# A change to a kernel

A Trainium2 kernel in raw Bass. Each change is traced through the code before it is run; then its result is given, and at the end why.

## The inputs

From the reference program:

~~~python
kernel_name = 'mk_flamingo_gated_d4_seqx_r8_5826b3'
~~~

The reference program's inputs, by name, type and shape:

~~~text
x: float32 [16, 128, 128]
ctx_1024: float32 [16, 128, 128]
mask_BxS2_bf0: bool [16, 128]
mask_1_bf1: bool [1]
g_xattn: float32 [4]
g_ffn: float32 [4]
L0_xattn_Wq: float32 [128, 1024]
L0_xattn_Wk: float32 [128, 1024]
L0_xattn_Wv: float32 [128, 1024]
L0_xattn_Wo: float32 [1024, 128]
L0_xattn_bo: float32 [128]
L0_ffn_cn_w1: float32 [128, 128]
L0_ffn_cn_b1: float32 [128]
L0_ffn_cn_w2: float32 [128, 64]
L0_ffn_cn_b2: float32 [64]
L0_ffn_cn_w3: float32 [64, 32]
L0_ffn_cn_b3: float32 [32]
L0_ffn_cn_w4: float32 [32, 1]
L0_ffn_cn_b4: float32 [1]
L0_ffn_gc_w1: float32 [128, 64]
L0_ffn_gc_b1: float32 [64]
L0_ffn_gc_w2: float32 [64, 32]
L0_ffn_gc_b2: float32 [32]
L0_ffn_gc_w3: float32 [32, 1]
L0_ffn_gc_b3: float32 [1]
L0_ffn_adaptive_range: float32 [1]
L1_xattn_Wv: float32 [128, 128]
L1_xattn_bv: float32 [128]
L1_xattn_Wk: float32 [128, 128]
L1_xattn_bk: float32 [128]
L1_xattn_Wq: float32 [128, 128]
L1_xattn_bq: float32 [128]
L1_xattn_Wo: float32 [128, 128]
L1_xattn_bo: float32 [128]
L1_ffn_gate_weight: float32 [16, 128]
L1_ffn_expert_up: float32 [16, 128, 64]
L1_ffn_expert_down: float32 [16, 64, 128]
L1_ffn_shared_up: float32 [128, 256]
L1_ffn_shared_down: float32 [256, 128]
L2_xattn_Wq: float32 [128, 128]
L2_xattn_bq: float32 [128]
L2_xattn_Wk: float32 [128, 128]
L2_xattn_bk: float32 [128]
L2_xattn_Wv: float32 [128, 128]
L2_xattn_bv: float32 [128]
L2_xattn_Wo: float32 [128, 128]
L2_xattn_bo: float32 [128]
L2_ffn_Wr: float32 [128, 8]
L2_ffn_br: float32 [8]
L2_ffn_W1: float32 [8, 128, 512]
L2_ffn_b1: float32 [8, 512]
L2_ffn_W2: float32 [8, 512, 128]
L2_ffn_b2: float32 [8, 128]
L3_xattn_Wq: float32 [128, 128]
L3_xattn_Wk: float32 [128, 128]
L3_xattn_Wv: float32 [128, 128]
L3_xattn_Wo: float32 [128, 128]
L3_ffn_gate_w: float32 [512, 128]
L3_ffn_up_w: float32 [512, 128]
L3_ffn_down_w: float32 [128, 512]
L3_ffn_s_in: float32 [1]
L3_ffn_s_in_down: float32 [1]
~~~

## The kernel

This version passes the check below. Parts that the changes do not touch are left out, as marked.

~~~python
from contextlib import ExitStack
import numpy as np
import concourse.bass as bass
from concourse import mybir
F32 = mybir.dt.float32
BF16 = mybir.dt.bfloat16
U32 = mybir.dt.uint32
U8 = mybir.dt.uint8
ALU = mybir.AluOpType
ACT = mybir.ActivationFunctionType
AX = mybir.AxisListType.X
P = 128
SEQS = 16
GROUPS = 2
PER = 2
# ... lines 16 to 21 left out
GATES = 8
# ... lines 23 to 40 left out
    for name, width in items:
# ... lines 42 to 107 left out
class Signal:
    def __init__(self, semaphore):
        self.semaphore, self.raised, self.seen = semaphore, 0, 0
    def up(self, by=1):
        self.raised += by
        return self.semaphore, by
    def next(self, by=1):
        self.seen += by
        return self.semaphore, self.seen
    def so_far(self):
        return self.semaphore, self.raised
class Bank:
    def __init__(self, tensor, sem, k):
        self.t = tensor
        self.filled = {e: Signal(sem(f"bank{k}_filled_for_{e}")) for e in ("scalar", "vector")}
        self.emptied = {e: Signal(sem(f"bank{k}_emptied_by_{e}")) for e in ("scalar", "vector")}
        self.last = None
    def free(self):
        return [self.last] if self.last else []
    def hand(self, to, last_by=None):
        self.last = self.emptied[last_by or to].next()
        return self.filled[to].up()
def build(nc, x, ctxT, keymask, energy_mask, weights, setup_w, vectors, rows, consts, consts16, out):
    turns = SEQS // TURN
    with ExitStack() as stack:
        def sb(name, shape, dtype=F32):
            return stack.enter_context(nc.sbuf_tensor(name, [P, *shape], dtype))
        def sem(name):
            return stack.enter_context(nc.semaphore(name))
# ... lines 137 to 141 left out
        gate = sb("tanh_gates", [GATES])
# ... lines 143 to 146 left out
        coef = sb("coupling_coefs", [4])
        e_mask = sb("energy_mask_sb", [1], U8)
# ... lines 149 to 155 stand in the diff
            return wt[:, at:at + n]
        def C(name):
# ... lines 158 to 172 left out
        groups = []
        for g in range(GROUPS):
# ... lines 175 to 178 left out
            G.ctxT = sb(n("ctxT"), [PER, P])
            G.xn = sb(n("xn"), [PER, P])
            G.xnT = sb(n("xnT"), [PER, P])
# ... lines 182 to 190 left out
            G.P = sb(n("P"), [HEADS, P])
            G.f4 = G.P[:, :, :].rearrange("p (f a) b -> p f (a b)", f=4)
            G.PT = sb(n("PT"), [HEADS, P])
            G.tables = [G.PT, G.P]
            G.OT = sb(n("OT"), [BIG_CHUNKS, P])
            G.parts = sb(n("weight_parts"), [PER, PARTS * EXPERTS1], BF16)
            G.partsT = sb(n("weight_parts_T"), [PER, P], BF16)
# ... lines 198 to 203 stand in the diff
            G.maskT = sb(n("maskT"), [PER, P], BF16)
            G.mask = sb(n("mask"), [PER, P], BF16)
            G.small = sb(n("small"), [208])
            G.f16 = sb(n("f16"), [HID3], BF16)
            G.fT = sb(n("fT"), [CHUNKS3, P], BF16)
            G.x_in = sem(n("x_loaded"))
# ... lines 210 to 215 stand in the diff
            G.to_pool = Signal(sem(n("variance_for_gpsimd")))
            G.from_pool = Signal(sem(n("rstd_by_gpsimd")))
            G.normed = Signal(sem(n("vector_rows_for_tensor")))
            G.for_act = Signal(sem(n("vector_result_for_scalar")))
            G.for_dve = Signal(sem(n("scalar_result_for_vector")))
            G.cleared = Signal(sem(n("block_table_cleared_by_gpsimd")))
            groups.append(G)
        psum = [stack.enter_context(nc.psum_tensor(f"bank{k}", [P, 512], F32)) for k in range(8)]
        banks = [Bank(psum[k], sem, k) for k in range(8)]
        for g, G in enumerate(groups):
            G.b = banks[4 * g:4 * g + 4]
        vstep, astep, pstep = Signal(sem("vector_step")), Signal(sem("scalar_step")), Signal(sem("gpsimd_step"))
        loads = {n: sem(n) for n in ("first_weights_loaded", "weights_loaded", "setup_loaded", "consts_loaded", "vectors_loaded")}
        setup_act = sem("setup_scalar")
        setup_dve = sem("setup_vector")
        setup_pe = sem("setup_tensor")
        setup_pool = sem("setup_gpsimd")
        def link(eng, signal, ins):
            ins.then_inc(*signal.up())
            eng.wait_ge(*signal.so_far())
        def quantize(dve, src, blocks, scale, tmp, amax, out16, done):
# ... lines 237 to 252 left out
            wide = [P, blocks, FP4_BLOCK]
# ... lines 254 to 261 left out
            nc.vector.tensor_tensor(out16.rearrange("p (n k) -> p n k", k=FP4_BLOCK), yb,
                                           a.unsqueeze(2).broadcast_to(wide), ALU.mult).then_inc(*done)
# ... lines 264 to 269 left out
        swm = idle.RD[:, 0, 0:12]
        first_weights = WEIGHTS["wo0"][0] + WEIGHTS["wo0"][1]
        with nc.Block() as block:
# ... lines 273 to 292 left out
            def _(dve):
                dve.wait_ge(loads["vectors_loaded"], 48)
                dve.wait_ge(loads["consts_loaded"], 32)
                dve.tensor_scalar(coef[:, 0:1], V("range"), 0.3, None, ALU.mult)
                dve.tensor_scalar(coef[:, 1:2], V("range"), 0.7, None, ALU.mult)
# ... lines 298 to 304 stand in the diff
        clear = [s.semaphore for s in LAYER_SIGNALS] + [s for G in groups for s in (G.x_in, G.c_in, G.stored)]
        numbers = sorted(s.num for s in clear)
# ... lines 307 to 317 left out
        both = PER * P
        def flat(t):
            return t.rearrange("p a b -> p (a b)")
        def load(sp, G, turn):
            at = bass.ds(turn * TURN + PER * groups.index(G), PER)
            sp.dma_start(G.ctxT[:, :, :], ctxT[at].rearrange("s d t -> d s t")).then_inc(G.c_in, 16)
# ... lines 324 to 328 left out
        def program(block, lanes, turn, load_next):
# ... lines 330 to 343 left out
            for G in groups:
                G.loading = G is groups[0]
                G.restore = G is groups[0] and turn is not None
                G.scalar_done, G.ctx_free, G.x_final = [], None, None
            @block.tensor
            def _(pe):
                mm = pe.matmul
# ... lines 351 to 362 stand in the diff
                    claim(bank)
                    pe.wait_ge(*G.normed.next())
                    for s in range(PER):
                        last = pe.transpose(bank.t[:, s * P:(s + 1) * P], G.xn[:, s, :], ident)
                    last.then_inc(*bank.hand("scalar"))
                    G.xnT_ready = bank.last
                def big_T(G, s, w, src, ready):
                    if ready:
                        pe.wait_ge(*ready)
                    taken = []
                    for i, to in enumerate(("scalar", "vector")):
# ... lines 374 to 378 left out
                        last.then_inc(*bank.hand(to))
                        taken.append(bank.last)
                    return taken
                def big_v(G, s):
                    for i in range(2):
                        bank = G.b[2 + i]
                        claim(bank)
                        mm(bank.t[:, :], G.ctxT[:, s, :], W("wv0")[:, 512 * i:512 * i + 512], start=True, stop=True)\
                            .then_inc(*bank.hand("scalar"))
                    G.v_ready = [G.b[2].last, G.b[3].last]
                def small_T(G, s, bank, w, src, ready, rot):
                    if ready:
                        pe.wait_ge(*ready)
# ... lines 392 to 395 left out
                    last.then_inc(*bank.hand("vector"))
                    return [bank.last]
                def small_kv(G, s, layer):
# ... lines 399 to 401 left out
                    mm(bank.t[:, 0:P], G.ctxT[:, s, :], W(f"wv{layer}"), start=True, stop=True).then_inc(*bank.hand("scalar"))
# ... lines 403 to 405 left out
                def scores(G, s, layer, quads=range(QUADS)):
# ... lines 407 to 419 left out
                    for qd in quads:
# ... lines 421 to 434 left out
                        last.then_inc(*bank.filled["vector"].up())
                        bank.last = G.probs.next()
                def probs_T(G, quads):
                    for qd in quads:
# ... lines 439 to 442 left out
                        last.then_inc(*bank.hand("vector" if qd < 2 else "scalar"))
                def pv_big(G):
# ... lines 445 to 448 left out
                    for i in range(2):
# ... lines 450 to 456 left out
                        last.then_inc(*bank.hand(("scalar", "vector")[i]))
                        G.o_ready.append(bank.last)
                def pv_small(G, s, layer):
                    for w in G.v_ready:
                        pe.wait_ge(*w)
                    if layer == 1:
                        pe.wait_ge(*G.block_T.next())
                    elif layer == 2 or s == 0:
                        for b in G.b:
                            pe.wait_ge(*b.last)
# ... lines 467 to 476 stand in the diff
                    bank = G.b[2 + s] if layer % 2 else G.b[3]
                    claim(bank)
                    if layer != 3:
                        mm(bank.t[:, 0:P], ones_row, R(f"bo{layer}"), start=True, stop=False)
# ... lines 481 to 486 left out
                    last.then_inc(*bank.hand("vector"))
                def mask_T(G):
                    for s in range(PER):
# ... lines 490 to 493 left out
                        pe.transpose(bank.t[:, 0:64].bitcast(BF16), G.maskT[:, s, :], ident16).then_inc(*bank.hand("scalar"))
                def attention(layer):
# ... lines 496 to 499 left out
                    def begin(G):
                        if layer == 0:
                            if G.loading:
                                pe.wait_ge(G.c_in, 16)
# ... lines 504 to 583 left out
                def flow_ffn(G):
# ... lines 585 to 614 left out
                    last.then_inc(*bank.hand("vector"))
                    yield
                def logits(G, name, n, bias):
# ... lines 618 to 620 left out
                    for s in range(PER):
                        last = mm(bank.t[:, s * n:(s + 1) * n], G.xnT[:, s, :], W(name), start=True, stop=bias is None)
                        if bias is not None:
                            last = mm(bank.t[:, s * n:(s + 1) * n], ones_row, bias, start=False, stop=True)
                    last.then_inc(*bank.hand("scalar" if bias is None else "vector"))
                    return bank.last
                def moe_ffn(G):
                    yield
                    yield
# ... lines 630 to 637 stand in the diff
                        claim(bank)
# ... lines 639 to 646 stand in the diff
                    bank = G.b[1]
                    claim(bank)
# ... lines 649 to 651 left out
                    last.then_inc(*bank.hand("vector"))
                    wT_ready = bank.last
                    yield
                    for i in range(PAIRS1 // 2):
# ... lines 656 to 661 left out
                        last.then_inc(*bank.hand("vector"))
# ... lines 663 to 677 left out
                    last.then_inc(*bank.hand("vector"))
                    yield
                def top_p_ffn(G):
# ... lines 681 to 686 left out
                    h_ready = {}
                    for k in range(EXPERTS2 + LAG2):
                        e = k - LAG2
                        if e >= 0:
                            if e == 0:
# ... lines 692 to 696 left out
                                last.then_inc(*bank.hand("vector"))
# ... lines 698 to 701 left out
                                last.then_inc(*bank.hand("vector"))
# ... lines 703 to 711 left out
                            last.then_inc(*bank.hand("vector"))
# ... lines 713 to 720 left out
                def fp4_ffn(G):
                    def turn_hidden(s):
# ... lines 723 to 726 left out
                            last = pe.transpose(bank.t[:, 64 * c:64 * c + 64].bitcast(BF16), G.f16[:, c * P:(c + 1) * P], ident16)
                        last.then_inc(*bank.hand("scalar"))
# ... lines 729 to 736 stand in the diff
                        pe.wait_ge(*ready)
                        for c in range(CHUNKS3):
                            last = mm(bank.t[:, 0:P], G.fT[:, c, :], down3q[:, c, :], start=c == 0, stop=c == CHUNKS3 - 1)
                        last.then_inc(*bank.hand("vector"))
# ... lines 741 to 747 left out
                    last.then_inc(*bank.hand("scalar"))
# ... lines 749 to 752 left out
                    for s in range(PER):
                        for _ in range(FP4_STEPS):
                            yield
                        ready = turn_hidden(s)
# ... lines 757 to 782 left out
            def _(dve):
                step = lambda ins, signal=vstep: link(dve, signal, ins)
                def stats(G, src):
                    for s in range(PER):
                        step(dve.bn_stats(G.stats[:, s, :], src[:, s, :]))
                    for s in range(PER):
                        ins = dve.bn_aggr(G.mean_var[:, s, :], G.stats[:, s, :])
                        ins.then_inc(*(G.to_pool if s else vstep).up())
                def norm_apply(G, src, to):
                    dve.wait_ge(*vstep.so_far())
                    dve.wait_ge(*G.to_pool.so_far())
                    dve.wait_ge(*G.from_pool.next())
                    for s in range(PER):
# ... lines 796 to 807 stand in the diff
                    if what == "q":
                        step(dve.tensor_scalar(G.QT[:, 4:8, :].rearrange("p c t -> p (c t)"), bank.t[:, :], 64 ** -0.5, None,
                                               ALU.mult), bank.emptied["vector"])
                        return
                    for half in range(2):
                        rows = slice(64 * half, 64 * half + 64)
                        src = bank.t[rows, :].rearrange("p (c t) -> p c t", c=4)
                        step(dve.tensor_copy(G.KB[rows, 4:8, half, :], src), bank.emptied["vector"] if half else vstep)
                def spread_small(G, k, dst, factors, bias, rot):
                    bank = G.b[k]
                    dve.wait_ge(*bank.filled["vector"].next())
                    src, wide = bank.t[:, 0:P], factors.unsqueeze(2).broadcast_to(quad_wide)
                    if rot is not None:
# ... lines 821 to 824 left out
                        src, bias = t, None
                    src = src.unsqueeze(1).broadcast_to(quad_wide)
# ... lines 827 to 830 left out
                def maximum(G, s, qd):
                    bank = G.b[qd]
                    dve.wait_ge(*bank.filled["vector"].next())
                    dve.tensor_reduce(G.nmax[:, s, 4 * qd:4 * qd + 4], bank.t[:, :].rearrange("p (j k) -> p j k", j=4), AX,
                                      ALU.max, negate=True).then_inc(*G.maxed.up())
                def normalise(G, s, qd):
                    heads = slice(4 * qd, 4 * qd + 4)
                    dve.wait_ge(*G.exped.next())
                    step(dve.reciprocal(G.sums[:, s, 1, heads], G.sums[:, s, 0, heads]))
                    dve.tensor_tensor(G.P[:, heads, :], G.P[:, heads, :],
                                      G.sums[:, s, 1, heads].unsqueeze(2).broadcast_to(quad_wide), ALU.mult)\
                       .then_inc(*G.probs.up())
                def store_PT(G, qd):
                    bank = G.b[qd]
                    dve.wait_ge(*bank.filled["vector"].next())
                    dve.tensor_copy(G.PT[:, 4 * qd:4 * qd + 4, :].rearrange("p h q -> p (h q)"), bank.t[:, :])\
                       .then_inc(*bank.emptied["vector"].up())
                def block_scores(G, s):
                    bank = G.b[3 - s]
                    dve.wait_ge(*bank.filled["vector"].next())
                    sc = bank.t[:, :].rearrange("p (h k) -> p h k", h=HEADS)
                    step(dve.tensor_reduce(G.nmax[:, s], sc, AX, ALU.max, negate=True))
                    dve.tensor_tensor(block_rows(G, s), sc, G.nmax[:, s].unsqueeze(2).broadcast_to([P, HEADS, BLOCK]), ALU.add)\
                       .then_inc(*G.maxed.up())
                def block_rows(G, s):
                    return G.OT[:, 4 * s:4 * s + 4, :].rearrange("p a b -> p (a b)").rearrange("p (h k) -> p h k", h=HEADS)
                def block_probs(G, s):
                    dve.wait_ge(*G.exped.next())
# ... lines 859 to 862 left out
                    step(dve.tensor_tensor(e, e, G.sums[:, s, 1].unsqueeze(2).broadcast_to([P, HEADS, BLOCK]), ALU.mult))
                    dve.transpose(G.QT[:, 4 * s:4 * s + 4, :].rearrange("p a b -> p (a b)"), G.OT[:, 4 * s:4 * s + 4, :].rearrange("p a b -> p (a b)"))\
                       .then_inc(*G.maxed.up())
                def store_O(G, s, layer):
                    bank = G.b[1] if layer == 0 else G.b[s] if layer % 2 else G.b[0]
                    dve.wait_ge(*bank.filled["vector"].next())
# ... lines 869 to 875 stand in the diff
                def make_mask(G):
                    if G.loading:
                        dve.wait_ge(G.x_in, 32)
                    step(dve.tensor_scalar(G.keyneg[:, :], G.key8[:, :], NEVER, None, ALU.mult))
                    for s in range(PER):
                        ins = dve.tensor_scalar(G.maskT[:, s, :], C16("causal_T"), G.keyneg[:, s:s + 1], None, ALU.min)
                        ins.then_inc(*(G.normed if s else vstep).up())
                def attention(layer):
                    def update(G, s):
                        if layer == 0 and s == 0 and G.restore:
                            dve.wait_ge(G.stored, 16)
                        residual(G, 2 + s if layer % 2 else 3, s, layer, G.x if layer else G.x0)
                    def begin(G):
                        src = G.x if layer else G.x0
                        if layer == 0:
# ... lines 891 to 896 stand in the diff
                                if s:
                                    yield
# ... lines 899 to 977 left out
                def flow_ffn(G):
# ... lines 979 to 983 left out
                    for cycle in range(3):
                        if cycle == 0:
                            dve.wait_ge(*G.scalar_done.pop(0))
# ... lines 987 to 993 left out
                        if cycle == 0:
                            dve.wait_ge(*G.scalar_done.pop(0))
                            step(dve.tensor_scalar(G.small[:, 8:10], G.small[:, 6:8], coef[:, 1:2], 0.1, ALU.mult, ALU.add))
                        bank = G.b[3]
                        dve.wait_ge(*G.scalar_done.pop(0))
                        c = G.PT[:, 6:8, :]
                        for s in range(PER):
                            dve.tensor_scalar(G.PT[:, 6 + s, :], G.PT[:, 6 + s, :], coef[:, 0:1], G.small[:, 8 + s:9 + s],
                                              ALU.mult, ALU.add).then_inc(*vstep.up())
                        dve.wait_ge(*vstep.so_far())
                        dve.wait_ge(*bank.filled["vector"].next())
                        step(dve.tensor_tensor(c, bank.t[:, 0:both].rearrange("p (s t) -> p s t", s=PER), c, ALU.mult))
                        step(dve.tensor_tensor(G.xnT[:, :, :], G.xnT[:, :, :], c, ALU.add), bank.emptied["vector"])
                        yield
# ... lines 1008 to 1014 stand in the diff
                    for s in range(PER):
                        dve.tensor_tensor(t1[:, s], other[:, s], own[:, s], ALU.is_gt).then_inc(*vstep.up())
                        dve.tensor_tensor(t2[:, s], other[:, s], own[:, s], ALU.is_equal).then_inc(*vstep.up())
# ... lines 1018 to 1023 stand in the diff
                    step(dve.tensor_tensor(t1, t1, t2, ALU.add))
                    if out is not None:
                        step(dve.tensor_reduce(out, t1, AX, ALU.add))
                def tables(G, n):
# ... lines 1028 to 1030 left out
                def moe_ffn(G):
                    stats(G, G.x)
                    yield
                    norm_apply(G, G.x, G.normed)
                    yield
# ... lines 1036 to 1042 stand in the diff
                    t8 = [G.f4[:, 0, 8 * i:8 * i + 8] for i in range(8)]
                    hi, lo = t[0], t[1]
                    dve.tensor_tensor(hi, v[:, :, 0, :], v[:, :, 1, :], ALU.max).then_inc(*vstep.up())
                    step(dve.tensor_tensor(lo, v[:, :, 0, :], v[:, :, 1, :], ALU.min))
                    dve.tensor_tensor(t8[0], hi[:, :, 0], hi[:, :, 1], ALU.max).then_inc(*vstep.up())
                    dve.tensor_tensor(t8[1], hi[:, :, 0], hi[:, :, 1], ALU.min).then_inc(*vstep.up())
# ... lines 1049 to 1055 stand in the diff
                    step(dve.tensor_scalar(t8[3], t8[3], 1.5, None, ALU.is_lt))
                    masked = G.f4[:, 1, 0:32]
# ... lines 1058 to 1069 stand in the diff
                    step(dve.tensor_reduce(tot, rk.rearrange("p (s e) -> p s e", s=PER), AX, ALU.add))
                    step(dve.tensor_scalar(tot, tot, 1e-20, None, ALU.add))
                    step(dve.reciprocal(tot, tot))
                    w = G.small[:, 0:PER * n]
                    for s in range(PER):
                        step(dve.tensor_scalar(G.small[:, s * n:(s + 1) * n], rk[:, s * n:(s + 1) * n], tot[:, s:s + 1], 2.5,
# ... lines 1076 to 1085 left out
                    dve.wait_ge(*bank.filled["vector"].next())
                    dve.tensor_copy(flat(G.partsT[0:PARTS * n, :, :]), bank.t[0:PARTS * n, 0:P].bitcast(BF16))\
                       .then_inc(*bank.emptied["vector"].up())
# ... lines 1089 to 1102 stand in the diff
                    yield
                    norm_apply(G, G.x, G.normed)
# ... lines 1105 to 1110 left out
                    dve.wait_ge(*bank.filled["vector"].next())
                    step(dve.tensor_copy(lg, bank.t[:, 0:PER * n].rearrange("p (s e) -> p s e", s=PER)), bank.emptied["vector"])
                    step(dve.tensor_reduce(m, lg, AX, ALU.max))
                    dve.tensor_tensor(lg, lg, m.unsqueeze(2).broadcast_to([P, PER, n]), ALU.subtract).then_inc(*G.for_act.up())
                    yield
                    def relu(e):
                        for c in range(0, CHUNKS2, 2):
                            bank = G.b[0]
                            dve.wait_ge(*bank.filled["vector"].next())
                            at = e * CHUNKS2 + c
                            j = (e % 2) * 8 + 2 * c
                            dve.tensor_scalar(flat(G.PT[:, j:j + 2, :]), bank.t[:, 0:both], V("b1_2")[:, at:at + 1], 0.0,
                                              ALU.add, ALU.max).then_inc(*bank.emptied["vector"].up())
# ... lines 1124 to 1127 left out
                    t1, t2 = tables(G, n)
                    def accumulate(e):
                        if e == 0:
                            bank = G.b[2]
                            dve.wait_ge(*bank.filled["vector"].next())
                            step(dve.tensor_copy(acc, bank.t[:, 0:both]), bank.emptied["vector"])
                        bank = G.b[3 - e % 2]
                        dve.wait_ge(*bank.filled["vector"].next())
                        for s in range(PER):
                            a = acc[:, s * P:(s + 1) * P]
                            ins = dve.scalar_tensor_tensor(a, bank.t[:, s * P:(s + 1) * P], G.small[:, s * n + e:s * n + e + 1], a,
                                                           ALU.mult, ALU.add)
                            ins.then_inc(*(bank.emptied["vector"] if s else vstep).up())
                        dve.wait_ge(*vstep.so_far())
                        dve.wait_ge(*bank.emptied["vector"].so_far())
                    for k in range(n + LAG2):
                        if k > LAG2:
                            accumulate(k - LAG2 - 1)
                        if k == LAG2:
                            bank = G.b[2]
                            dve.wait_ge(*bank.filled["vector"].next())
                            dve.tensor_copy(flat(G.RD[0:n, :, :]), bank.t[0:n, 0:both]).then_inc(*bank.emptied["vector"].up())
# ... lines 1150 to 1161 left out
                        if k == 1:
                            dve.tensor_reduce(cnt.rearrange("p (s e) -> p s e", s=PER), t1, AX, ALU.add).then_inc(*vstep.up())
# ... lines 1164 to 1171 left out
                            step(dve.tensor_tensor(G.small[:, 0:PER * n], pr, cum, ALU.mult), G.normed)
                        yield
                    accumulate(n - 1)
                    step(dve.scalar_tensor_tensor(flat(G.x[:, :, :]), acc, gate[:, 6:7], flat(G.x[:, :, :]), ALU.mult, ALU.add))
# ... lines 1176 to 1185 stand in the diff
                    def finish(s):
                        bank = G.b[3]
                        dve.wait_ge(*bank.filled["vector"].next())
                        step(dve.tensor_scalar(G.f4[:, 3, 0:P], bank.t[:, 0:P], fp4_scale[:, 2:3], gate[:, 7:8], ALU.mult, ALU.mult))
                        step(dve.tensor_tensor(G.x[:, s, :], G.x[:, s, :], G.f4[:, 3, 0:P], ALU.add), bank.emptied["vector"])
# ... lines 1191 to 1210 left out
                def weights_stage(_):
                    for i, n in enumerate(("gate3", "up3", "down3")):
                        if i == 0:
                            dve.wait_ge(loads["setup_loaded"], 16)
                        dve.tensor_reduce(swm[:, i:i + 1], S(n), AX, ALU.max, apply_absolute_value=True)\
                           .then_inc(setup_dve, 1)
                    yield
                    dve.wait_ge(setup_pool, 3)
                    step(dve.reciprocal(swm[:, 6:9], swm[:, 3:6]))
# ... lines 1220 to 1226 stand in the diff
                        yield from quantize(dve, S(n), 32, swm[:, 6 + i:7 + i], tmp, idle.small[:, 0:128], sq[:, i, :],
                                            (setup_dve, 1))
# ... lines 1229 to 1235 left out
            def _(pool):
                def power(stage):
                    def run(G):
                        pool.wait_ge(*G.to_pool.next())
                        link(pool, pstep, pool.tensor_scalar(G.rstd[:, 0, :], G.mean_var[:, :, 1], EPS, None, ALU.add))
                        pool.tensor_tensor(G.rstd[:, 1, :], G.rstd[:, 0, :], minus_half[:, :], ALU.pow)\
                            .then_inc(*G.from_pool.up())
                        if stage == 2:
                            pool.memset(G.tables[0][:, :, :], 0.0)
                            pool.memset(G.tables[1][:, :, :], 0.0).then_inc(*G.cleared.up())
# ... lines 1246 to 1255 left out
            def _(act):
                def take(G, k, dst, src=None, func=ACT.Copy, **how):
# ... lines 1258 to 1263 stand in the diff
                    def store_k(G):
                        bank = G.b[0]
                        act.wait_ge(*bank.filled["scalar"].next())
                        for half in range(2):
                            rows = slice(64 * half, 64 * half + 64)
                            ins = act.activation(G.KB[rows, 0:4, half, :], bank.t[rows, :].rearrange("p (c t) -> p c t", c=4), ACT.Copy)
                            if half == 0:
                                ins.then_inc(*astep.up())
                                act.wait_ge(*astep.so_far())
                        ins.then_inc(*bank.emptied["scalar"].up())
# ... lines 1274 to 1278 left out
                    def exponentials(G, s, quads):
                        for qd in quads:
                            act.wait_ge(*G.maxed.next())
                            for j in range(4):
                                h = 4 * qd + j
                                ins = act.activation(G.P[:, h, :], G.b[qd].t[:, j * P:(j + 1) * P], ACT.Exp, bias=G.nmax[:, s, h:h + 1],
                                                     accum_out=G.sums[:, s, 0, h:h + 1])
                            ins.then_inc(*G.exped.up())
# ... lines 1287 to 1343 left out
                    def light_stage(G):
                        yield from begin(G)
                        if layer == 1:
                            for s in range(PER):
                                act.wait_ge(*G.maxed.next())
                                e = flat(G.OT[:, 4 * s:4 * s + 4, :])
                                act.activation(e, e, ACT.Exp).then_inc(*G.exped.up())
                                yield
                            for s in range(PER):
                                yield
                                act.wait_ge(*G.maxed.next())
                                turned = flat(G.QT[:, 4 * s:4 * s + 4, :]).rearrange("p (h q) -> p h q", h=HEADS)
                                if s == 0:
                                    act.wait_ge(*G.cleared.next())
                                for b in range(BLOCKS):
                                    own = slice(BLOCK * b, BLOCK * b + BLOCK)
                                    ins = act.activation(G.tables[s][own, :, own], turned[own], ACT.Copy)
                                ins.then_inc(*G.block_T.up())
                                yield
                        else:
# ... lines 1364 to 1371 stand in the diff
                    yield
                    yield
                    copy_T(G)
                    yield
                    for cycle in range(3):
# ... lines 1377 to 1388 left out
                        take(G, 0, flat(G.PT[:, 6:8, :]), lambda t: t[:, 0:both], ACT.Tanh, bias=coef[:, 2:3], scale=0.5)
                        yield
                        yield
                def moe_ffn(G):
                    yield
# ... lines 1394 to 1405 stand in the diff
                    yield
                    copy_T(G)
                    yield
                    act.wait_ge(*G.for_act.next())
                    act.activation(G.small[:, 32:48], G.small[:, 32:48], ACT.Exp).then_inc(*G.for_dve.up())
                    yield
                    for e in range(EXPERTS2):
                        if e >= LAG2:
                            yield
                        for c in (1, 3):
                            at = e * CHUNKS2 + c
                            j = (e % 2) * 8 + 2 * c
                            take(G, 1, flat(G.PT[:, j:j + 2, :]), lambda t: t[:, 0:both], ACT.Relu, bias=V("b1_2")[:, at:at + 1])
# ... lines 1419 to 1425 stand in the diff
                    yield
                    silu()
# ... lines 1428 to 1436 left out
                def weights_stage(_):
                    act.wait_ge(setup_pe, 4)
                    for i in range(2):
                        act.activation(rot_w[:, i, :], psum[4 + i][:, 0:P], ACT.Copy)
                        ins = act.activation(rot_b[:, i:i + 1], psum[6 + i][:, 0:1], ACT.Copy)
                    ins.then_inc(setup_act, 1)
# ... lines 1443 to 1489 left out
    I = {k: np.asarray(v) for k, v in inputs.items()}
# ... lines 1491 to 1503 left out
    for layer in (1, 2, 3):
# ... lines 1505 to 1522 left out
    for layer in (1, 2):
# ... lines 1524 to 1526 left out
    for layer in (1, 2):
# ... lines 1528 to 1553 left out
~~~

## The check

Each version is built for the chip and then run in the instruction-level simulator with its race detector on. The run must end, and the outputs must be finite and agree with the reference within bounds. A version can fail by a data race, a semaphore race, a deadlock, NaN or inf, wrong values, a read of memory that it has not written, or a refusal by the build. The simulator fills memory that was never written with NaN and refuses most reads of bytes that still belong to an earlier tile.

## Change 1, to the kernel above

~~~diff
--- before.py
+++ after.py
@@ -149,7 +149,8 @@
         quad1 = sb("quad_masked", [QUADS])
         up3q = sb("gate_up_fp4_T", [2, HID3], BF16)
         down3q = sb("down_fp4_T", [CHUNKS3, P], BF16)
-        fp4_scale = sb("fp4_scales", [3])
+        fp4_scale = sb("fp4_scales", [5])
+        half_gate5 = sb("half_gate_of_layer1_ffn", [1])
         minus_half = sb("minus_half", [PER])
         def W(name):
             at, n = WEIGHTS[name]
@@ -198,6 +199,7 @@
             G.xfT = sb(n("x_fp4_T"), [PER, P], BF16)
             G.RD = sb(n("RD"), [2, P])
             G.sums = sb(n("sums"), [PER, 2, HEADS])
+            G.ctx_sum = sb(n("ctx_sum"), [PER])
             G.nmax = sb(n("nmax"), [PER, HEADS])
             G.key8 = sb(n("key8"), [PER], U8)
             G.keyneg = sb(n("keyneg"), [PER])
@@ -210,6 +212,7 @@
             G.stored = sem(n("x_stored"))
             G.c_in = sem(n("ctx_loaded"))
             G.maxed = Signal(sem(n("maxima_for_scalar")))
+            G.tanhed = Signal(sem(n("tanh_for_vector")))
             G.exped = Signal(sem(n("exponentials_for_vector")))
             G.probs = Signal(sem(n("probabilities_for_tensor")))
             G.block_T = Signal(sem(n("block_probabilities_T_for_tensor")))
@@ -298,7 +301,7 @@
                 dve.tensor_scalar(coef[:, 2:3], V("cn_b4"), 0.5, None, ALU.mult)
                 dve.tensor_scalar(coef[:, 3:4], V("gc_b3"), 0.5, None, ALU.mult)
                 dve.tensor_scalar(quad1[:, :], C("quad_scaled"), e_mask[:, 0:1], None, ALU.mult)
-        LAYER_SIGNALS = [s for G in groups for s in (G.maxed, G.exped, G.probs, G.block_T, G.cleared, G.to_pool, G.from_pool,
+        LAYER_SIGNALS = [s for G in groups for s in (G.tanhed, G.maxed, G.exped, G.probs, G.block_T, G.cleared, G.to_pool, G.from_pool,
                                                      G.normed, G.for_act, G.for_dve)]
         LAYER_SIGNALS += [s for b in banks for d in (b.filled, b.emptied) for s in d.values()]
         LAYER_SIGNALS += [vstep, astep, pstep]
@@ -351,12 +354,12 @@
                 def claim(bank):
                     for w in bank.free():
                         pe.wait_ge(*w)
-                def product(G, k, view, lhsT, rhs, to, ready=None):
+                def product(G, k, view, lhsT, rhs, to, ready=None, last_by=None):
                     bank = G.b[k]
                     if ready:
                         pe.wait_ge(*ready)
                     claim(bank)
-                    mm(view(bank.t), lhsT, rhs, start=True, stop=True).then_inc(*bank.hand(to))
+                    mm(view(bank.t), lhsT, rhs, start=True, stop=True).then_inc(*bank.hand(to, last_by))
                     return bank.last
                 def norm_T(G):
                     bank = G.b[0]
@@ -467,10 +470,12 @@
                     bank = G.b[s] if layer % 2 else G.b[0]
                     claim(bank)
                     PT = G.tables[s] if layer % 2 else G.PT
+                    if layer == 3:
+                        mm(bank.t[:, 0:P], W("wv3"), G.ctx_sum[:, s:s + 1].broadcast_to([P, P]), start=True, stop=False)
                     for j in range(4):
                         for qd in range(QUADS):
                             last = mm(bank.t[32 * qd:32 * qd + 32, 0:P], G.VB[:, s, qd, 32 * j:32 * j + 32], PT[:, 4 * qd + j, :],
-                                      start=j == 0, stop=j == 3)
+                                      start=j == 0 and layer != 3, stop=j == 3)
                     last.then_inc(*bank.hand("vector"))
                     G.o_ready = G.o_ready + [bank.last] if layer % 2 and s else [bank.last]
                 def project(G, s, layer):
@@ -630,8 +635,8 @@
                     norm_T(G)
                     yield
                     G.scalar_done.append(logits(G, "route1", EXPERTS1, None))
-                    h_ready = [product(G, 2 + i, lambda t: t[:, 0:both], W("shared_up1")[:, i * P:(i + 1) * P], G.xnT[:, :, :], "scalar")
-                               for i in range(2)]
+                    h_ready = [product(G, 2 + i, lambda t: t[:, 0:both], W("shared_up1")[:, i * P:(i + 1) * P], G.xnT[:, :, :], "scalar",
+                                       last_by="vector") for i in range(2)]
                     yield
                     for i in range(PAIRS1 // 2):
                         bank = G.b[i % 2]
@@ -639,8 +644,7 @@
                         for p in (2 * i, 2 * i + 1):
                             last = mm(bank.t[:, (p % 2) * both:(p % 2 + 1) * both], W("up1")[:, p * P:(p + 1) * P], G.xnT[:, :, :],
                                       start=True, stop=True)
-                        last.then_inc(*bank.hand("scalar"))
-                        G.scalar_done.append(bank.last)
+                        last.then_inc(*bank.hand("scalar", last_by="vector"))
                         yield
                     yield
                     yield
@@ -729,8 +733,7 @@
                         return bank.last
                     def gate_up(s):
                         for i, to in enumerate(("scalar", "vector")):
-                            product(G, 1 + i, lambda t: t[:, :], G.xfT[:, s, :], up3q[:, i, :], to)
-                        G.scalar_done.append(G.b[1].last)
+                            product(G, 1 + i, lambda t: t[:, :], G.xfT[:, s, :], up3q[:, i, :], to, last_by="vector")
                     def down(ready):
                         bank = G.b[3]
                         claim(bank)
@@ -796,12 +799,12 @@
                         ins = dve.tensor_scalar(G.xn[:, s, :], src[:, s, :], G.mean_var[:, s, 0:1], G.rstd[:, 1, s:s + 1],
                                                 ALU.subtract, ALU.mult)
                         ins.then_inc(*(to if s else vstep).up())
-                def residual(G, k, s, n, src):
+                def residual(G, k, s, n, src, factor=None):
                     bank = G.b[k]
                     dve.wait_ge(*bank.filled["vector"].next())
                     xs, old = (G.x[:, s, :], src[:, s, :]) if s is not None else (flat(G.x[:, :, :]), flat(src[:, :, :]))
                     width = P if s is not None else both
-                    step(dve.scalar_tensor_tensor(xs, bank.t[:, 0:width], gate[:, n:n + 1], old, ALU.mult, ALU.add), bank.emptied["vector"])
+                    step(dve.scalar_tensor_tensor(xs, bank.t[:, 0:width], gate[:, n:n + 1] if factor is None else factor, old, ALU.mult, ALU.add), bank.emptied["vector"])
                 def store_big(G, what):
                     bank = G.b[1]
                     dve.wait_ge(*bank.filled["vector"].next())
@@ -869,7 +872,7 @@
                     if layer == 0:
                         ins = dve.tensor_copy(flat(G.OT[:, 4:8, :]), bank.t[:, :])
                     elif layer == 3:
-                        ins = dve.tensor_copy(G.OT[:, s, :], bank.t[:, 0:P])
+                        ins = dve.tensor_scalar(G.OT[:, s, :], bank.t[:, 0:P], 0.5, None, ALU.mult)
                     else:
                         ins = dve.tensor_scalar(G.OT[:, s if layer == 1 else 0, :], bank.t[:, 0:P], V(f"bv{layer}"), None, ALU.add)
                     ins.then_inc(*bank.emptied["vector"].up())
@@ -891,6 +894,9 @@
                             make_mask(G)
                         stats(G, src)
                         if layer == 0:
+                            if G.loading:
+                                dve.wait_ge(G.c_in, 16)
+                            step(dve.tensor_reduce(G.ctx_sum[:, :], G.ctxT[:, :, :], AX, ALU.add))
                             store_big(G, "k")
                         else:
                             for s in range(PER):
@@ -1008,7 +1014,7 @@
                     yield
                     residual(G, 1, None, 4, G.x)
                     yield
-                def rank(v, n, t1, t2, before, out, wide=False):
+                def rank(v, n, t1, t2, before, out, wide=None):
                     shape = [P, PER, n, n]
                     other = v.unsqueeze(2).broadcast_to(shape)
                     own = v.unsqueeze(3).broadcast_to(shape)
@@ -1018,6 +1024,7 @@
                     dve.wait_ge(*vstep.so_far())
                     if wide:
                         yield
+                        wide()
                     for s in range(PER):
                         dve.tensor_tensor(t2[:, s], t2[:, s], before, ALU.mult).then_inc(*vstep.up())
                     dve.wait_ge(*vstep.so_far())
@@ -1036,7 +1043,15 @@
                     yield
                     yield
                     n = EXPERTS1
+                    def silu(k, dst, width):
+                        bank = G.b[k]
+                        dve.wait_ge(*G.tanhed.next())
+                        step(dve.scalar_tensor_tensor(dst, dst, 1.0, bank.t[:, 0:width], ALU.add, ALU.mult), bank.emptied["vector"])
+                    def silu_pairs(i):
+                        silu(i % 2, flat(G.PT[:, 4 * i:4 * i + 4, :]), 2 * both)
                     dve.wait_ge(*G.scalar_done.pop(0))
+                    step(dve.tensor_scalar(G.small[:, 32:64], G.small[:, 32:64], 1.0, None, ALU.add))
+                    step(dve.reciprocal(G.small[:, 32:64], G.small[:, 32:64]))
                     sc = G.small[:, 32:64]
                     v = sc.rearrange("p (s g a b) -> p (s g) a b", s=PER, g=4, a=2)
                     t = [G.small[:, 100 + 16 * i:116 + 16 * i].rearrange("p (m b) -> p m b", b=2) for i in range(4)]
@@ -1049,7 +1064,10 @@
                     step(dve.tensor_tensor(t8[2], lo[:, :, 0], lo[:, :, 1], ALU.max))
                     step(dve.tensor_tensor(t8[1], t8[1], t8[2], ALU.max))
                     step(dve.tensor_tensor(t8[0], t8[0], t8[1], ALU.add))
-                    yield
+                    for i in range(2):
+                        silu(2 + i, flat(G.OT[:, 2 * i:2 * i + 2, :]), both)
+                    yield
+                    silu_pairs(0)
                     gs = t8[0].rearrange("p (s g) -> p s g", s=PER)
                     t1, t2 = tables(G, 4)
                     yield from rank(gs, 4, t1, t2, C("before4").rearrange("p (i j) -> p i j", i=4), t8[3].rearrange("p (s g) -> p s g", s=PER))
@@ -1058,12 +1076,14 @@
                     step(dve.tensor_tensor(masked.rearrange("p (m k) -> p m k", k=4), sc.rearrange("p (m k) -> p m k", k=4),
                                            t8[3].unsqueeze(2).broadcast_to([P, 8, 4]), ALU.mult))
                     yield
+                    silu_pairs(1)
                     t1, t2 = tables(G, n)
                     rk = G.f4[:, 1, 32:64]
                     yield from rank(masked.rearrange("p (s e) -> p s e", s=PER), n, t1, t2,
                                     C("before16").rearrange("p (i j) -> p i j", i=n),
-                                    rk.rearrange("p (s e) -> p s e", s=PER), wide=True)
-                    yield
+                                    rk.rearrange("p (s e) -> p s e", s=PER), wide=lambda: silu_pairs(2))
+                    yield
+                    silu_pairs(3)
                     step(dve.tensor_scalar(rk, rk, 3.5, None, ALU.is_lt))
                     step(dve.tensor_tensor(rk, rk, sc, ALU.mult))
                     tot = t8[4][:, 0:PER]
@@ -1089,14 +1109,13 @@
                     yield
                     for i in range(PAIRS1 // 2):
                         bank = G.b[2 + i % 2]
-                        dve.wait_ge(*G.scalar_done.pop(0))
                         dve.wait_ge(*bank.filled["vector"].next())
                         h = flat(G.PT[:, 4 * i:4 * i + 4, :])
                         dve.tensor_tensor(h, bank.t[:, :], h, ALU.mult).then_inc(*bank.emptied["vector"].up())
                         yield
                     yield
                     yield
-                    residual(G, 0, None, 5, G.x)
+                    residual(G, 0, None, 5, G.x, half_gate5[:, :])
                     yield
                 def top_p_ffn(G):
                     stats(G, G.x)
@@ -1176,10 +1195,14 @@
                     yield
                 def fp4_ffn(G):
                     def hidden(s):
+                        bank = G.b[1]
+                        dve.wait_ge(*G.tanhed.next())
+                        step(dve.scalar_tensor_tensor(G.f4[:, 3, :], G.f4[:, 2, :], 1.0, bank.t[:, :], ALU.add, ALU.mult),
+                             bank.emptied["vector"])
                         bank = G.b[2]
-                        dve.wait_ge(*G.scalar_done.pop(0))
                         dve.wait_ge(*bank.filled["vector"].next())
-                        step(dve.scalar_tensor_tensor(G.f4[:, 3, :], bank.t[:, :], fp4_scale[:, 1:2], G.f4[:, 2, :], ALU.mult, ALU.mult), bank.emptied["vector"])
+                        step(dve.scalar_tensor_tensor(G.f4[:, 3, :], bank.t[:, :], fp4_scale[:, 4:5], G.f4[:, 3, :], ALU.mult, ALU.mult),
+                             bank.emptied["vector"])
                     def quantize_hidden():
                         yield from quantize(dve, G.f4[:, 3, :], HID3 // FP4_BLOCK, V("s_down"), (G.f4[:, 0, :], G.f4[:, 1, :]),
                                             G.small[:, 0:128], G.f16[:, :], G.normed.up())
@@ -1220,7 +1243,10 @@
                     step(dve.tensor_scalar(swm[:, 6:9], swm[:, 6:9], 448.0 * 6.0, None, ALU.mult))
                     step(dve.tensor_scalar(swm[:, 9:11], swm[:, 6:8], V("s_in"), None, ALU.mult))
                     step(dve.tensor_scalar(swm[:, 11:12], swm[:, 8:9], V("s_down"), None, ALU.mult))
-                    step(dve.reciprocal(fp4_scale[:, :], swm[:, 9:12]))
+                    step(dve.reciprocal(fp4_scale[:, 0:3], swm[:, 9:12]))
+                    step(dve.tensor_scalar(fp4_scale[:, 3:4], fp4_scale[:, 0:1], 0.5, None, ALU.mult))
+                    dve.tensor_scalar(fp4_scale[:, 4:5], fp4_scale[:, 1:2], fp4_scale[:, 3:4], None, ALU.mult)
+                    dve.tensor_scalar(half_gate5[:, :], gate[:, 5:6], 0.5, None, ALU.mult)
                     yield
                     tmp = (idle.f4[:, 0, :], idle.f4[:, 1, :])
                     for i, n in enumerate(("gate3", "up3", "down3")):
@@ -1258,6 +1284,10 @@
                     bank = G.b[k]
                     act.wait_ge(*bank.filled["scalar"].next())
                     act.activation(dst, src(bank.t), func, **how).then_inc(*bank.emptied["scalar"].up())
+                def half_tanh(G, k, dst, src, scale=0.5):
+                    bank = G.b[k]
+                    act.wait_ge(*bank.filled["scalar"].next())
+                    act.activation(dst, src(bank.t), ACT.Tanh, scale=scale).then_inc(*G.tanhed.up())
                 def copy_T(G):
                     take(G, 0, flat(G.xnT[:, :, :]), lambda t: t[:, 0:both])
                 def attention(layer):
@@ -1364,8 +1394,8 @@
                             for s in range(PER):
                                 for quads in ((0, 1), (2, 3)):
                                     for qd in quads:
-                                        take(G, qd, flat(G.tables[s][:, 4 * qd:4 * qd + 4, :]), lambda t: t[:, :], ACT.Sigmoid,
-                                             scale=8 ** -0.5)
+                                        take(G, qd, flat(G.tables[s][:, 4 * qd:4 * qd + 4, :]), lambda t: t[:, :], ACT.Tanh,
+                                             scale=0.5 * 8 ** -0.5)
                                     yield
                     return light_stage if layer % 2 else softmax_stage
                 def flow_ffn(G):
@@ -1394,12 +1424,12 @@
                     yield
                     copy_T(G)
                     yield
-                    take(G, 1, G.small[:, 32:64], lambda t: t[:, 0:32], ACT.Sigmoid)
+                    take(G, 1, G.small[:, 32:64], lambda t: t[:, 0:32], ACT.Exp, scale=-1.0)
                     for i in range(2):
-                        take(G, 2 + i, flat(G.OT[:, 2 * i:2 * i + 2, :]), lambda t: t[:, 0:both], ACT.Silu)
+                        half_tanh(G, 2 + i, flat(G.OT[:, 2 * i:2 * i + 2, :]), lambda t: t[:, 0:both])
                     yield
                     for i in range(PAIRS1 // 2):
-                        take(G, i % 2, flat(G.PT[:, 4 * i:4 * i + 4, :]), lambda t: t[:, :], ACT.Silu)
+                        half_tanh(G, i % 2, flat(G.PT[:, 4 * i:4 * i + 4, :]), lambda t: t[:, :])
                         yield
                 def top_p_ffn(G):
                     yield
@@ -1419,7 +1449,7 @@
                         yield
                 def fp4_ffn(G):
                     def silu():
-                        take(G, 1, G.f4[:, 2, :], lambda t: t[:, :], ACT.Silu, scale=fp4_scale[:, 0:1])
+                        half_tanh(G, 1, G.f4[:, 2, :], lambda t: t[:, :], scale=fp4_scale[:, 3:4])
                     for _ in range(2 + FP4_STEPS):
                         yield
                     take(G, 0, flat(G.xfT[:, :, :]), lambda t: t[:, 0:P].bitcast(BF16))
~~~

### Trace

1. The diff in order.
   - `fp4_scale` grows to 5 columns; `half_gate5`, `G.ctx_sum` and the signal `G.tanhed` are new; `tanhed` joins `LAYER_SIGNALS`.
   - `product` takes `last_by`.
   - `pv_small` gains a full-width matmul for layer 3.
   - The moe shared banks 2,3, the pair banks 0,1 and fp4 bank 1 now end with `emptied["vector"]`; their `scalar_done` appends go.
   - `residual` takes `factor`; `store_O` of layer 3 halves.
   - DVE `begin` reduces `ctxT`.
   - `rank` takes a callable `wide`; DVE gets `silu`, `silu_pairs`, a sigmoid tail and a new `hidden`.
   - `weights_stage` writes the new constants.
   - ACT uses Tanh and Exp in place of Sigmoid and Silu.

2. Sizes and semaphores. New SBUF is 8 + 4 bytes plus 8 per group, before padding. Each group now holds 14 semaphores (28), banks 32, steps 3, loads 5, setup 4: 72. The sorted `numbers` list may need consecutive numbers; `tanhed` is created between `maxed` and `exped`, and it is in the cleared list, so it leaves no hole.

3. Layer 3 algebra. sigmoid(z) = 0.5(1+tanh(z/2)); ACT scale is `0.5 * 8 ** -0.5`. The output needs 0.5(sum V + V tanh). `small_kv` makes V as ctxT.T @ W, so its sum over keys is W.T @ ctx_sum, which is `mm(bank.t[:, 0:P], W("wv3"), ctx_sum broadcast)`: rows are channels, every query column equal. Store multiplies by 0.5. A key with tanh = -1 cancels its V.

4. PSUM bits in `pv_small`. Could the tile matmuls overwrite the sum? The new one has start=True on 128 partitions and 128 columns, which clears and then sets the bits of all four quadrants. Trips j=0..3, qd=0..3 then have start=False and add, each in rows 32qd to 32qd+31. The Trainium skill's PSUM page states that addition where the bit is set. For layers 1 and 2 start stays j==0. The broadcast is a free-dimension step of 0 on an SBUF moving operand read, partition dim intact.

5. Who writes `ctx_sum` before PE reads it? DVE `begin` of layer 0, through `step`, for both columns (reduce of [P,2,128] to [P,2]). PE reads it in layer 3, after many DVE-raised `emptied` increments issued behind that step. The next turn's overwrite comes behind DVE waits on layer 3 PE output.

6. Is `ctxT` landed when DVE reads? `if G.loading: dve.wait_ge(G.c_in, 16)` matches PE's own line in `begin`. For group 1, neither engine waits here; DVE's `make_mask` skips `x_in` on the same condition. The lines that cover group 1's loads are left out. The overwrite by the next load follows PE's last use of ctxT, which depends on DVE results after this reduce. Nothing printed contradicts it, but this stays the least visible access.

7. Moe slots on PE: 0, 1 empty; 2 `norm_T` (b0); 3 logits b1 and shared b2,b3; 4..7 pairs 0..3 on b0,b1,b0,b1; 8, 9 empty; 10 weight transpose on b1. ACT: 2 copy, 3 Exp and two tanh, 4..7 pair tanh. DVE: 4 sigmoid tail and shared silu; 5 `silu_pairs(0)`; 6 `silu_pairs(1)` and the first part of the wide rank; 7 `silu_pairs(2)`; 8 `silu_pairs(3)`. Can PE pair 2 in slot 6 block for ever? It claims b0, freed by DVE in slot 5. Pair 3 in slot 7 claims b1, freed in slot 6. Slot 10 claims b1, freed in slot 8. All dependencies point backwards.

8. Counters. `hand("scalar", last_by="vector")` raises `filled["scalar"]` and advances seen of `emptied["vector"]`. ACT takes `filled["scalar"].next()` in `half_tanh` without raising `emptied["scalar"]`; DVE raises `emptied["vector"]` once per bank. `tanhed` goes 1,2 for shared and 3..6 for pairs, waited in the same order. Removed `scalar_done`: four pair appends with four pops, and two gate appends with two pops in `hidden`. The logits entry still has its pop.

9. Does `h_ready` still mean finished data? `bank.last` is now the vector count raised by the (t+1)*x write into `OT`, so PE reads completed values. Bank reads are ordered: ACT's tanh completes, raises `tanhed`, then DVE reads the same bank; no concurrent PSUM read. The reuse by PE follows DVE and therefore ACT.

10. Router. Exp with scale -1 gives e^-x; DVE waits the logits pop, then `step` adds 1 and `step` inverts in place, each waited. `small[:, 32:64]` is read only afterwards. Result is sigmoid, finite for ordinary logits.

11. `rank` with `wide`: the two lambdas touch PT, whereas comparison scratch is in `tables`, whose lines are left out; PT was also ACT's destination in those same slots. `if wide:` yields and calls after `vstep.so_far()` was waited. The None default skips both.

12. Scale of moe. Shared and routed hidden values are both 2*silu, and the down products land in b0 together; `half_gate5` = gate/2 restores them. It is written in `weights_stage` without an increment. Could its later DVE read be stale? Later DVE instructions carry increments waited on the same strict FIFO engine, long before moe. The stage also fills `rot_w`, which layer 2 needs, so it sits early. `gate` was written in setup; the exact line is left out, yet group 0's residual needs it too.

13. fp4. Tanh scale is 0.5*s0 (column 3, written by `step`). `f4[3]` = (t+1)*raw gate; then up * column 4 * `f4[3]`, column 4 = s1*0.5*s0. The product equals silu(s0 g)*s1 u. Column 4 reads column 3 after a waited step. Each `scalar_tensor_tensor` has one PSUM tensor. Does ACT for s=1 overwrite `f4[2]` too soon? PE claims b1 only after DVE emptied it, which follows the `f4[2]` read.

14. Weighing. No fault emerges in slots, counts, bits or factors. The riskiest new access is DVE's read of `ctxT`, closed for group 0 by `dve.wait_ge(G.c_in, 16)` and for group 1 by left-out lines that also serve PE. Forecast: the version runs to the end with matching values.

Verdict before the run: it passes the check (chance of passing: 77 in 100).

### Result

The version passed the check.

## Why change 1 passed

A near version failed with a data race:

~~~text
RaceCondition: Single-core race (core 0)
READ(ctxT_0) without proper synchronization with prior op WRITE(ctxT_0) that updates ctx_loaded_0 to 16, but this READ only waited on ctx_loaded_0 >= 0 since its last clear or decrement (16 increments before that are not counted). The prior op is SDMA packets on HWDGE queue of SP (qSPDynamicHW) engines 0,1,2,3,4,5,6,7,8,9,10,11,12,13,14,15 (#14 on engine 0).
[cut]
~~~

From that version to this one:

~~~diff
--- before.py
+++ after.py
@@ -894,7 +894,8 @@
                             make_mask(G)
                         stats(G, src)
-                        if layer == 3:
+                        if layer == 0:
+                            if G.loading:
+                                dve.wait_ge(G.c_in, 16)
                             step(dve.tensor_reduce(G.ctx_sum[:, :], G.ctxT[:, :, :], AX, ALU.add))
-                        if layer == 0:
                             store_big(G, "k")
                         else:
~~~

The weakest point is the new Vector-engine read of `G.ctxT`, a buffer that an SP DMA fills and that printed code otherwise shows the Tensor engine reading. In the passing version the reduce stands under `if layer == 0:` and behind `if G.loading: dve.wait_ge(G.c_in, 16)`. The load carries `.then_inc(G.c_in, 16)`, and the Trainium skill's DMA page says that only the full 16 means all data has landed.

The near version reduced under `if layer == 3:` with no wait of its own on `G.c_in`. The message names the read and write of `ctxT_0` and says the read "only waited on ctx_loaded_0 >= 0". What decides: the load that the message names comes after the last clear, so it is the next turn's load, and a read of a DMA-filled buffer must also be ordered with the load that overwrites it; nothing ordered the layer 3 read and that load. The Tensor engine's own `pe.wait_ge(G.c_in, 16)` stands in layer 0, not at layer 3, so it does not order the layer 3 read with the next load. The message adds that 16 increments before the last clear or decrement are not counted, and the printed `clear` list holds `G.c_in`; where that clear stands relative to layer 3 is in lines left out.

The fix moves the read and adds the wait together; neither alone was run. The sum still reaches layer 3 because `G.ctx_sum` is a separate buffer, and the full-width `start=True` matmul sets the written bits that the tile matmuls then add onto.

On a chip. No chip run of this version is shown, and a pass in the simulator leaves that open.

The trace in hindsight. The forecast was right. Step 6 bears on it: it noted that the overwrite by the next load depends on DVE results after this reduce, an order that the near version's layer 3 read did not have. Step 4 closed the PSUM accumulation, and steps 7 to 9 closed the bank handover.

One detail in step 11 is false: it speaks of two lambdas, but the diff passes only one, `wide=lambda: silu_pairs(2)`, and the first `rank` call keeps the default None. The forecast does not depend on it. The recount gives 72 semaphores (28 + 32 + 3 + 5 + 4), and slots 4 to 8 for the Vector engine's activation work.

Step 6 rested on left-out lines for when the next load overwrites `ctxT`, and steps 6 and 14 for group 1's arrival. Step 11 rested on left-out lines for the scratch of `tables`, and step 12 for the write of `gate`. The pass settles these doubts for the simulator only.

To carry over. When a change makes an engine read a DMA-filled buffer that another engine already reads, check that the new read is ordered after the full count on the load's semaphore, and that the next load into the buffer is ordered after the new read.
